# A change to a kernel

A Trainium2 kernel in raw Bass. Each change is traced through the code before it is run; then its result is given, and at the end why.

## The inputs

The reference program's inputs, by name, type and shape:

~~~text
x: float32 [8, 128, 128]
cond_1024: float32 [8, 128]
ctx_1024: float32 [8, 120, 128]
L0_xcond_w_ada: float32 [128, 1152]
L0_xcond_b_ada: float32 [1152]
L0_xcond_w_qkv: float32 [128, 384]
L0_xcond_b_qkv: float32 [384]
L0_xcond_w_so: float32 [128, 128]
L0_xcond_b_so: float32 [128]
L0_xcond_w_q: float32 [128, 128]
L0_xcond_b_q: float32 [128]
L0_xcond_w_kv: float32 [128, 256]
L0_xcond_b_kv: float32 [256]
L0_xcond_w_co: float32 [128, 128]
L0_xcond_b_co: float32 [128]
L0_xcond_w_m1: float32 [128, 1024]
L0_xcond_b_m1: float32 [1024]
L0_xcond_w_m2: float32 [512, 128]
L0_xcond_b_m2: float32 [128]
L1_xcond_W_mod: float32 [128, 768]
L1_xcond_b_mod: float32 [768]
L1_xcond_W_qkv: float32 [128, 384]
L1_xcond_b_qkv: float32 [384]
L1_xcond_W_proj: float32 [128, 128]
L1_xcond_b_proj: float32 [128]
L1_xcond_W_qc: float32 [128, 128]
L1_xcond_b_qc: float32 [128]
L1_xcond_W_kvc: float32 [128, 256]
L1_xcond_b_kvc: float32 [256]
L1_xcond_W_cproj: float32 [128, 128]
L1_xcond_b_cproj: float32 [128]
L1_xcond_W_mlp1: float32 [128, 512]
L1_xcond_b_mlp1: float32 [512]
L1_xcond_W_mlp2: float32 [512, 128]
L1_xcond_b_mlp2: float32 [128]
L2_xcond_Wq: float32 [128, 128]
L2_xcond_bq: float32 [128]
L2_xcond_Wkv: float32 [128, 256]
L2_xcond_bkv: float32 [256]
L2_xcond_Wp: float32 [128, 128]
L2_xcond_bp: float32 [128]
L2_xcond_Wss_q: float32 [128, 256]
L2_xcond_bss_q: float32 [256]
L2_xcond_Wss_kv: float32 [128, 256]
L2_xcond_bss_kv: float32 [256]
L3_xcond_ln1_w: float32 [256, 128]
L3_xcond_ln1_b: float32 [256]
L3_xcond_ln2_w: float32 [256, 128]
L3_xcond_ln2_b: float32 [256]
L3_xcond_ln3_w: float32 [256, 128]
L3_xcond_ln3_b: float32 [256]
L3_xcond_qkv_w: float32 [384, 128]
L3_xcond_sa_out_w: float32 [128, 128]
L3_xcond_q_w: float32 [128, 128]
L3_xcond_k_w: float32 [128, 128]
L3_xcond_v_w: float32 [128, 128]
L3_xcond_ca_out_w: float32 [128, 128]
L3_xcond_ffn_w1: float32 [512, 128]
L3_xcond_ffn_b1: float32 [512]
L3_xcond_ffn_w2: float32 [128, 512]
L3_xcond_ffn_b2: float32 [128]
~~~

## The kernel

This version passes the check below. Parts that the changes do not touch are left out, as marked.

~~~python
from contextlib import ExitStack
import numpy as np
import concourse.bass as bass
from concourse import mybir
F32 = mybir.dt.float32
BF16 = mybir.dt.bfloat16
ALU = mybir.AluOpType
ACT = mybir.ActivationFunctionType
AX = mybir.AxisListType.X
B, L, C, LC = 8, 128, 128, 120
H = 16
D = C // H
G = 4
J = H // G
SHIFT = 32
# ... lines 16 to 21 stand in the diff
NMOD = len(MODS)
NVEC = 2 * NMOD + GATED
class Blk:
    def __init__(self, kind, name, mod=None, eps=1e-6, windows=1, ctx=None, rope=False, bias=True, gate=None, act=None):
        self.kind, self.name, self.mod, self.eps, self.windows = kind, name, mod, eps, windows
        self.ctx, self.rope, self.bias, self.gate, self.act = ctx, rope, bias, gate, act
        self.attn = kind != "mlp"
        self.keys = LC if ctx is not None else L
BLOCKS = [
    Blk("soft", "sa0", mod=0, windows=2, gate=0),
    Blk("topk", "xa0", mod=1, ctx=0, gate=1),
    Blk("mlp", "ml0", mod=2, gate=2, act=ACT.Silu),
    Blk("soft", "sa1", mod=3, gate=3),
    Blk("soft", "xa1", ctx=1),
# ... lines 36 to 41 left out
NBLK = len(BLOCKS)
BIASED = [n for n, k in enumerate(BLOCKS) if k.bias and k.attn]
# ... lines 44 to 55 left out
for _k in BLOCKS:
    for _w, _n in ((("q", 1), ("k", 1), ("v", 1), ("o", 1)) if _k.attn
                   else (("b1", CH * (2 if _k.act == ACT.Silu else 1)), ("b2", 1))):
        if _k.bias:
# ... lines 60 to 68 stand in the diff
        def sem(name):
            return ctx.enter_context(nc.semaphore(name))
        def sems(name, n=G):
            return [sem(f"{name}{i}") for i in range(n)]
        bank_a = [ctx.enter_context(nc.psum_tensor(f"bank_a{i}", [128, 512], F32)) for i in range(2)]
        bank_b = [ctx.enter_context(nc.psum_tensor(f"bank_b{i}", [128, 512], F32)) for i in range(2)]
        bank_o = ctx.enter_context(nc.psum_tensor("bank_o", [128, 512], F32))
        bank_p = ctx.enter_context(nc.psum_tensor("bank_p", [128, 512], F32))
        bank_f = ctx.enter_context(nc.psum_tensor("bank_f", [128, 512], F32))
# ... lines 78 to 81 left out
        c_sb = sb("c_sb", [128, CTOT])
# ... lines 83 to 86 left out
        mods = sb("mods", [128, NVEC * B])
        bprime = sb("bprime", [128, NBLK])
        gbias = sb("gbias", [128, GATED * B])
# ... lines 90 to 95 left out
        cnorm = sb("cnorm", [LC, 2 * B * C])
        half_neg = sb("half_neg", [128, 2 * B])
        ident = c_sb[:, 0:128]
# ... lines 99 to 106 stand in the diff
        rstd = sb("rstd", [128, 2])
        xn = [sb(f"xn{i}", [128, C]) for i in range(2)]
        ht = [sb(f"ht{i}", [128, L]) for i in range(2)]
        cslot = [sb(f"cslot{i}", [128, LC]) for i in range(2)]
# ... lines 111 to 120 stand in the diff
        mres = sb("mres", [128, H])
        mparts = sb("mparts", [128, 3 * H], BF16)
        mt = sb("mt", [128, L], BF16)
        pt = [sb(f"pt{i}", [128, 512]) for i in range(2)]
        ot = sb("ot", [128, 2 * L])
        rec = sb("rec", [128, H])
# ... lines 127 to 136 left out
        x_in, w_in, small_in, wmod_in, ctx_in = sem("x_in"), sems("w_in", 5), sem("small_in"), sem("wmod_in"), sem("ctx_in")
        silu_c, consts_made, pads_zero, pads_made = sem("silu_c"), sem("consts_made"), sem("pads_zero"), sem("pads_made")
        mods_mm, mods_add, mods_made, bp_mm, bp_made = (
            sem("mods_mm"), sem("mods_add"), sem("mods_made"), sem("bp_mm"), sem("bp_made"))
        gb_made = sem("gb_made")
        c_stat, c_aggr, c_eps, c_rstd, c_norm, c_tr, c_out = (
# ... lines 143 to 151 stand in the diff
        t8_done, tmr_done, t16_done, s3_done, mask_done, p_done = (
            sems("t8_done"), sems("tmr_done"), sems("t16_done"), sems("s3_done"), sems("mask_done"), sems("p_done"))
        b_done, pt_done, pv_done = sems("b_done"), sems("pt_done"), sems("pv_done", G - 1)
        o_done, o_free = sem("o_done"), sem("o_free")
        otn_done, rec_done, on_done, ont_done, ontc_done = (
            sem("otn_done"), sem("rec_done"), sem("on_done"), sem("ont_done"), sem("ontc_done"))
        y_done, yt_done, yb_done, xadd_done = sem("y_done"), sem("yt_done"), sem("yb_done"), sem("xadd_done")
        act_done, hid_done = sem("act_done"), sem("hid_done")
        stored = sem("stored")
        def before(n, *kinds):
# ... lines 162 to 167 stand in the diff
            return before(n, "soft")
        def topk_(n):
# ... lines 170 to 176 left out
        class At:
            def __init__(self, eng, n, c, i=None, held=None):
                self.eng, self.n, self.c, self.i, self.held = eng, n, c, i, held
                self.k, self.u = BLOCKS[n], c % 2
            def value(self, scale, add):
                if self.i is None:
                    return scale * self.c + add
                key = (scale, scale * self.c + add)
                if key not in self.held:
                    self.held[key] = self.eng.snap(self.i * (2 * scale) + key[1])
                    self.eng.compute_val(self.held[key])
                return self.held[key]
            def span(self, width, at=0):
                return bass.ds(self.value(width, at), width)
# ... lines 191 to 202 stand in the diff
        def pipeline(eng, step):
# ... lines 204 to 220 stand in the diff
        def bcol(k, what, at=0):
            c = BCOL[k.name, what] + at
            return b_sb[:, c:c + 1]
        def heads4(ap, n):
            return ap.rearrange("p (j n) -> p j n", n=n)
# ... lines 226 to 231 left out
        def _(sp):
# ... lines 233 to 236 left out
            sp.dma_start(wmod_sb[:], wmod).then_inc(wmod_in, 16)
            sp.dma_start(ctx_sb[0][:], ctx_t).then_inc(ctx_in, 16)
            sp.dma_start(ctxn_sb[:].rearrange("p (b c) -> p b c", b=B), ctx_n.rearrange("b s c -> s b c")).then_inc(ctx_in, 16)
            lo = 0
# ... lines 241 to 248 stand in the diff
        @block.gpsimd
        def _(pool):
# ... lines 251 to 256 stand in the diff
                for t in vpad:
                    last = nc.gpsimd.memset(t[:].rearrange("p (g r) -> p g r", g=G)[:, :, 64 * j + 32 + j:64 * j + 33 + j], 1.0)
# ... lines 259 to 274 left out
            def rstd_of(a):
                u = a.u
                a.wait(aggr_done, all_(a.n), carry=(pads_made, 1))
                a.wait(xn_done, all_(a.n), 2, carry=(pads_made, 1))
                nc.gpsimd.tensor_scalar(vareps[:, u:u + 1], mv[:, 2 * u + 1:2 * u + 2], a.k.eps, None, ALU.add).then_inc(eps_done, 1)
                a.wait(eps_done, all_(a.n))
                nc.gpsimd.tensor_tensor(rstd[:, u:u + 1], vareps[:, u:u + 1], half_neg[:, 0:1], ALU.pow).then_inc(rstd_done, 1)
            def context_of(a):
                if a.k.ctx is None:
                    return
                if a.k.ctx and a.first:
                    pool.wait_ge(c_out, 10)
                if a.k.ctx == 0 and a.first:
# ... lines 288 to 308 stand in the diff
                for g in range(G):
                    cols = slice(g * J * LC, (g + 1) * J * LC)
                    a.wait(s3_done[g], topk_(a.n), carry=(pads_made, 1))
                    nc.gpsimd.tensor_scalar(s3[:, cols], s3[:, cols], TAKEN, None, ALU.is_le).then_inc(mask_done[g], 1)
                    a.wait(mask_done[g], topk_(a.n))
# ... lines 314 to 329 stand in the diff
        @block.scalar
        def _(sc):
            sc.dma_start(x_sb[0:L - SHIFT, :].rearrange("p (b c) -> p b c", b=B), x[:, SHIFT:L, :].rearrange("b t c -> t b c")).then_inc(x_in, 16)
            sc.dma_start(x_sb[L - SHIFT:L, :].rearrange("p (b c) -> p b c", b=B), x[:, 0:SHIFT, :].rearrange("b t c -> t b c")).then_inc(x_in, 16)
# ... lines 334 to 349 left out
            def modulate(a):
                a.wait(xnt_done, all_(a.n))
                a.wait(proj_done, all_(a.n), 2)
                if a.k.mod is None:
                    nc.scalar.activation(ht[a.u][:], bank_p[:, 0:L], ACT.Copy).then_inc(ht_done, 1)
# ... lines 355 to 371 stand in the diff
                    for j in range(J):
                        last = nc.scalar.activation(
                            dst[rows, :].rearrange("p (g r) -> p g r", g=G)[:, :, 72 * j:72 * j + D],
                            bank_m[rows, 128:256].rearrange("p (g j d) -> p g j d", g=G, j=J)[:, :, j, :], ACT.Copy)
                last.then_inc(v_done, 1)
# ... lines 377 to 429 left out
            def heads_out(a):
                if not a.k.attn:
                    return
                a.wait(ont_done, attn_(a.n))
                nc.scalar.activation(ont[:], bank_f[:, 0:L], ACT.Copy).then_inc(ontc_done, 1)
            def branch_out(a):
                if not a.k.attn:
# ... lines 437 to 456 stand in the diff
                if done is not None:
                    branch_out(done)
                if attn:
# ... lines 460 to 465 stand in the diff
            pipeline(sc, step)
        @block.vector
        def _(ve):
            ve.wait_ge(small_in, 64)
# ... lines 470 to 485 left out
            for e in range(2):
                for b in range(B):
                    last = nc.vector.tensor_scalar(
                        cnorm[:, (e * B + b) * C:(e * B + b + 1) * C], ctxn_sb[:, b * C:(b + 1) * C], cmv[:, 2 * b:2 * b + 1],
# ... lines 490 to 499 stand in the diff
                nc.vector.bn_aggr(mv[:, 2 * u:2 * u + 2], stat[:, 6 * u:6 * u + 6]).then_inc(aggr_done, 1)
            def normalise(a):
                u = a.u
                a.wait(rstd_done, all_(a.n))
                a.wait(xnt_done, all_(a.n), 2)
                nc.vector.tensor_scalar(xn[u][:], x_sb[:, a.span(C)], mv[:, 2 * u:2 * u + 1], rstd[:, u:u + 1],
                                        ALU.subtract, ALU.mult).then_inc(xn_done, 1)
            def rotate(a):
                if not (a.k.attn and a.k.rope):
                    return
# ... lines 510 to 516 stand in the diff
                last.then_inc(ropec_done, 1)
                for at, m, c, s in parts:
                    last = nc.vector.tensor_tensor(ropes[:, at:at + m], bank_p[:, 256 + at:256 + at + m], c_sb[:, CCOL[s]:CCOL[s] + m], ALU.mult)
# ... lines 520 to 527 stand in the diff
                a.wait(mparts_done, soft_(a.n), 1)
                nc.vector.tensor_reduce(nmax[:, g * J:(g + 1) * J], heads4(bank_a[g % 2][:, 0:J * n], n), AX, ALU.max,
                                        negate=True).then_inc(a_free[g], 1)
            def split(a):
                base = soft_(a.n)
# ... lines 533 to 566 left out
            def row_stage(a, g):
                if a.k.kind == "soft":
                    maximum(a, g)
                elif a.k.kind == "topk":
                    take_top(a, g)
            def divide(a):
                if not a.k.attn:
                    return
                a.wait(otn_done, attn_(a.n))
# ... lines 576 to 582 stand in the diff
            def add(a):
                a.wait(yb_done, all_(a.n))
                nc.vector.tensor_tensor(x_sb[:, a.span(C)], x_sb[:, a.span(C)], bank_f[:, 0:C], ALU.add).then_inc(xadd_done, 1)
            def hidden_gate(a):
# ... lines 587 to 590 left out
                for c in range(CH):
                    last = nc.vector.scalar_tensor_tensor(
# ... lines 593 to 634 stand in the diff
            pe.wait_ge(wmod_in, 16)
            pe.wait_ge(silu_c, 1)
            for v in range(NVEC):
                m = v % NMOD if v < 2 * NMOD else v - 2 * NMOD
                src = cond_sb if MODS[m].startswith("L3") else scond_sb
                last = nc.tensor.matmul(bank_p[:, v * B:(v + 1) * B], wmod_sb[:, v * C:(v + 1) * C], src[:], start=True, stop=True)
            last.then_inc(mods_mm, 1)
            for i in range(4):
                if i % 2 == 0:
                    pe.wait_ge(c_norm, i // 2 + 1)
                bank = (bank_b[0], bank_b[1], bank_o, bank_f)[i]
                for r in range(4):
# ... lines 647 to 660 stand in the diff
                if a.first:
                    if a.n and BLOCKS[a.n - 1].attn:
                        pe.wait_ge(qk_done, attn_(a.n))
# ... lines 664 to 670 stand in the diff
                a.wait(ht_done, all_(a.n))
# ... lines 672 to 682 stand in the diff
                        pe.wait_ge(mt_done, soft_(a.n))
                elif k.kind == "soft":
                    a.wait(mt_done, soft_(a.n), 1)
                nc.tensor.matmul(bank_m[0:n, 128:256], src, w(k, "v"), start=True, stop=True).then_inc(proj_done, 1)
            def scores_by_row(a, g):
                u, k = a.u, a.k
# ... lines 689 to 703 stand in the diff
                    return
                a.wait(mparts_done, soft_(a.n), carry=(consts_made, 1))
                a.wait(v_done, attn_(a.n), carry=(consts_made, 1))
                nc.tensor.transpose(bank_m[0:3 * H, 0:L // 2].bitcast(BF16), mparts[:], identb[:]).then_inc(mpt_done, 1)
            def scores_by_key(a, g):
# ... lines 709 to 713 left out
                if k.kind == "topk":
                    a.wait(p_done[g], topk_(a.n))
                    for j in range(J):
                        h = g * J + j
                        last = nc.tensor.transpose(bank[0:LC, j * L:(j + 1) * L], pn[:, h * LC:(h + 1) * LC], ident)
                    last.then_inc(b_done[g], 1)
# ... lines 720 to 740 stand in the diff
                n = k.keys
                q = L // k.windows
                a.wait(pt_done[g], attn_(a.n))
# ... lines 744 to 754 left out
                last.then_inc(pv_done[g] if g < G - 1 else o_done, 1)
            def sums_back(a):
# ... lines 757 to 765 stand in the diff
            def heads_back(a):
                if not a.k.attn:
# ... lines 768 to 770 left out
            def project_out(a):
# ... lines 772 to 774 left out
                nc.tensor.matmul(bank_f[:, 0:L], w(a.k, "o"), ont[:], start=True, stop=True).then_inc(y_done, 1)
            def branch_back(a):
                if a.k.attn:
# ... lines 778 to 784 stand in the diff
                    return
                u, k = a.u, a.k
                a.wait(ht_done, all_(a.n))
# ... lines 788 to 799 left out
            def down(a):
# ... lines 801 to 805 left out
                src = hid[u] if k.act == ACT.Silu else act[u]
                a.wait(o_free, all_(a.n), 1)
# ... lines 808 to 827 stand in the diff
                if done is not None:
# ... lines 829 to 846 stand in the diff
                if rows:
                    scores_by_row(nxt, 2)
                    scores_by_row(nxt, 3)
# ... lines 850 to 868 stand in the diff
def kernel(**inputs):
    import concourse.bacc as bacc
    from concourse.bass_utils import run_bass_kernel_spmd
    a = {k: np.asarray(v) for k, v in inputs.items()}
    def l0(s): return a["L0_xcond_" + s]
    def l1(s): return a["L1_xcond_" + s]
    def l2(s): return a["L2_xcond_" + s]
    def l3(s): return a["L3_xcond_" + s]
    def cut(m, i): return m[..., i * C:(i + 1) * C]
# ... lines 878 to 882 left out
    wmod = np.concatenate([cut(m[0], i) for m, i in scales + shifts + gates], axis=1)
    bmod = np.stack([cut(m[1], i) for m, i in scales + shifts + gates], axis=1)
# ... lines 885 to 908 stand in the diff
    arrays = {
        "x": a["x"], "cond_t": a["cond_1024"].T, "ctx_n": ctx, "ctx_t": ctx.transpose(2, 0, 1).reshape(C, B * LC),
        "wmod": wmod, "bmod": bmod, "wts": np.concatenate([m for k in BLOCKS for m in w[k.name]], axis=1),
        "bias": np.stack([v for k in BLOCKS for v in bs[k.name]], axis=1), "consts": shape_constants(),
    }
    arrays = {f"in_{k}": np.ascontiguousarray(v) for k, v in arrays.items()}
# ... lines 915 to 920 stand in the diff
~~~

## The check

Each version is built for the chip and then run in the instruction-level simulator with its race detector on. The run must end, and the outputs must be finite and agree with the reference within bounds. A version can fail by a data race, a semaphore race, a deadlock, NaN or inf, wrong values, a read of memory that it has not written, or a refusal by the build. The simulator fills memory that was never written with NaN and refuses most reads of bytes that still belong to an earlier tile.

## Change 1, to the kernel above

~~~diff
--- before.py
+++ after.py
@@ -16,6 +16,11 @@
 HID = 512
 CH = HID // C
 SCALE = float(D) ** -0.5
+S = H // 2
+R = 2 * D
+PARTS = 3
+Q_SLOTS = [(0, 3, 1), (0, 3, 1), (0, 2, 1)]
+K_SLOTS = [(0, 1, 3), (1, 1, 3), (2, 1, 2)]
 TAKEN = -3.0e38
 MODS = ["L0a", "L0c", "L0m", "L1a", "L1m", "L2q", "L2kv", "L31", "L32", "L33"]
 GATED = 5
@@ -60,9 +65,9 @@
             BCOL[_k.name, _w] = _at
             _at += _n
 BTOT = _at
-CCOL = {"ident": 0, "headmask": 128, "sel": 132, "cos": 148, "sin": 276, "cosc": 404, "sinc": 524, "groupmask": 644}
-CTOT = CCOL["groupmask"] + G
-def build(nc, x, cond_t, ctx_n, ctx_t, wmod, bmod, wts, bias, consts, out):
+CCOL = {"ident": 0, "headmask": 128, "sel": 130, "cos": 146, "sin": 274, "cosc": 402, "sinc": 522}
+CTOT = 642
+def build(nc, x, cond_t, ctx_n, ctx_t, wmod, bmod, wts, bias, consts, out, scratch):
     with ExitStack() as ctx:
         def sb(name, shape, dt=F32):
             return ctx.enter_context(nc.sbuf_tensor(name, shape, dt))
@@ -99,8 +104,7 @@
         identb = sb("identb", [128, 128], BF16)
         selcol = c_sb[:, CCOL["sel"]:CCOL["sel"] + H]
         sel = sb("sel", [128, H * 128], BF16)
-        headmask = c_sb[:, CCOL["headmask"]:CCOL["headmask"] + J]
-        groupmask = c_sb[:, CCOL["groupmask"]:CCOL["groupmask"] + G]
+        headmask = [c_sb[:, CCOL["headmask"] + j:CCOL["headmask"] + j + 1] for j in range(2)]
         stat = sb("stat", [128, 2 * 6])
         mv = sb("mv", [128, 2 * 2])
         vareps = sb("vareps", [128, 2])
@@ -111,10 +115,11 @@
         qk = [sb(f"qk{i}", [128, 2 * L]) for i in range(2)]
         ropec = sb("ropec", [128, 2 * L])
         ropes = sb("ropes", [128, 2 * L])
-        qbd = [sb(f"qbd{i}", [128, J * L]) for i in range(2)]
-        kbd = [sb(f"kbd{i}", [128, J * L]) for i in range(2)]
-        qgr = [sb(f"qgr{i}", [128, G * L]) for i in range(2)]
-        kgr = [sb(f"kgr{i}", [128, G * L]) for i in range(2)]
+        parts = [sb(f"parts{i}", [128, PARTS * 2 * L], BF16) for i in range(2)]
+        pres = sb("pres", [128, 2 * L])
+        qst = [sb(f"qst{i}", [128, S * L], BF16) for i in range(2)]
+        kst = [sb(f"kst{i}", [128, S * L], BF16) for i in range(2)]
+        qbd = [sb(f"qbd{i}", [128, 2 * S * L], BF16) for i in range(2)]
         vpad = [sb(f"vpad{i}", [128, H * 64]) for i in range(2)]
         vwin = [[sb(f"vwin{w}_{i}", [128, H * 64]) for i in range(2)] for w in range(2)]
         nmax = sb("nmax", [128, H])
@@ -143,9 +148,11 @@
             sem("c_stat"), sem("c_aggr"), sem("c_eps"), sem("c_rstd"), sem("c_norm"), sem("c_tr"), sem("c_out"))
         st_done, aggr_done, eps_done, rstd_done, xn_done = (
             sem("st_done"), sem("aggr_done"), sem("eps_done"), sem("rstd_done"), sem("xn_done"))
-        xnt_done, ht_done, proj_done = sem("xnt_done"), sem("ht_done"), sem("proj_done")
+        xnt_done, ht_done, qkp_done, proj_done = sem("xnt_done"), sem("ht_done"), sem("qkp_done"), sem("proj_done")
+        ph_done, pr_done, pm_done, parts_done = sem("ph_done"), sem("pr_done"), sem("pm_done"), sem("parts_done")
+        parts_out, q_in, k_in = sems("parts_out", 2), sems("q_in", 2), sems("k_in", 2)
         ctx_copied, ropec_done, ropes_done = sem("ctx_copied"), sem("ropec_done"), sem("ropes_done")
-        qk_done, v_done, kbd_done, qbd_done = sem("qk_done"), sem("v_done"), sem("kbd_done"), sem("qbd_done")
+        qk_done, v_done, qbd_done = sem("qk_done"), sem("v_done"), sem("qbd_done")
         a_done, a_free = sems("a_done"), sems("a_free")
         m1_done, r1_done, m2_done, mparts_done = sem("m1_done"), sem("r1_done"), sem("m2_done"), sem("mparts_done")
         mpt_done, mt_done = sem("mpt_done"), sem("mt_done")
@@ -162,6 +169,8 @@
             return B * sum(k.kind in kinds for k in BLOCKS[:n])
         def all_(n):
             return B * n
+        def xadd_(n):
+            return all_(n) + 1
         def attn_(n):
             return before(n, "soft", "topk")
         def soft_(n):
@@ -191,12 +200,20 @@
             def one(self, at):
                 return bass.ds(self.value(1, at), 1)
             def wait(self, semaphore, base, back=0, carry=None):
-                if self.i is None and base + self.c + 1 - back <= 0:
-                    return
-                value = self.value(1, base + 1 - back)
+                count = self.count(base, back)
                 if carry and self.i is not None:
                     self.eng.wait_ge(*carry)
-                self.eng.wait_ge(semaphore, value)
+                self.wait_count(semaphore, count)
+            def count(self, base, back=0):
+                return self.value(1, base + 1 - back)
+            def wait_count(self, semaphore, count):
+                if self.i is not None or count > 0:
+                    self.eng.wait_ge(semaphore, count)
+            def wait_dma(self, semaphores, base, dmas, back=0):
+                self.wait_count(semaphores[self.u], self.count_dma(base, dmas, back))
+            def count_dma(self, base, dmas, back=0):
+                unit = 16 * dmas
+                return self.value(unit // 2, unit * (base // 2 + 1 - back // 2) - unit // 2 * self.u)
             @property
             def first(self):
                 return self.i is None and self.c == 0
@@ -204,17 +221,18 @@
             def fixed(n, c):
                 n, c = n + c // B, c % B
                 return At(eng, n, c) if 0 <= n < NBLK else None
-            step(None, None, fixed(0, 0), fixed(0, 1))
+            near = (-1, 0, 1, 2, 3)
+            for c in (-3, -2, -1):
+                step(*(fixed(0, c + d) for d in near))
             for n in range(NBLK):
-                for c in (0, 1):
-                    step(*(fixed(n, c + d) for d in (-1, 0, 1, 2)))
+                step(*(fixed(n, d) for d in near))
                 with eng.Fori(0, 2) as i:
-                    for c in (2, 3):
+                    for c in (1, 2):
                         held = {}
-                        step(*(At(eng, n, c + d, i, held) for d in (-1, 0, 1, 2)))
-                for c in (6, 7):
-                    step(*(fixed(n, c + d) for d in (-1, 0, 1, 2)))
-            step(fixed(NBLK, -1), None, None, None)
+                        step(*(At(eng, n, c + d, i, held) for d in near))
+                for c in (5, 6, 7):
+                    step(*(fixed(n, c + d) for d in near))
+            step(fixed(NBLK, -1), None, None, None, None)
         def w(k, what, n=C, at=0):
             c = WCOL[k.name, what] + at
             return w_sb[:, c:c + n]
@@ -241,8 +259,30 @@
             for s, hi in zip(w_in[1:], WSPLIT[1:]):
                 lo = WSPLIT[w_in.index(s) - 1]
                 sp.dma_start(w_sb[:, lo:hi], wts[:, lo:hi]).then_inc(s, 16)
+            part_of = [scratch[u].rearrange("p q f t -> f (p q) t") for u in range(2)]
+            def parts_to_slots(a):
+                if not a.k.attn:
+                    return
+                u, base = a.u, attn_(a.n)
+                made, used = a.count(base), a.count(base, 2)
+                out, read = a.count_dma(base, 1), a.count_dma(base, len(Q_SLOTS), 2)
+                a.wait_count(parts_done, made)
+                a.wait_count(q_in[u], read)
+                a.wait_count(k_in[u], read)
+                sp.dma_start(part_of[u], parts[u][:].rearrange("f (pq t) -> f pq t", t=L)).then_inc(parts_out[u], 16)
+                a.wait_count(parts_out[u], out)
+                for i, (tensor, slots, sem_in) in enumerate(((qst[u], Q_SLOTS, q_in[u]), (kst[u], K_SLOTS, k_in[u]))):
+                    a.wait_count((qbd_done, b_done[G - 1])[i], used)
+                    at = 0
+                    for first, n, times in slots:
+                        src = scratch[u][first:first + n, i].rearrange("p (r s) t -> p r (s t)", s=S)
+                        if times > 1:
+                            src = src.broadcast_to([times, R, S * L])
+                        sp.dma_start(tensor[at:at + n * times * R, :], src).then_inc(sem_in, 16)
+                        at += n * times * R
+            pipeline(sp, lambda done, now, nxt, aft, far: parts_to_slots(aft) if aft is not None else None)
             for b in range(B):
-                sp.wait_ge(xadd_done, all_(NBLK - 1) + b + 1)
+                sp.wait_ge(xadd_done, xadd_(NBLK - 1) + b + 1)
                 sp.dma_start(out[b, SHIFT:L, :], x_sb[0:L - SHIFT, b * C:(b + 1) * C]).then_inc(stored, 16)
                 sp.dma_start(out[b, 0:SHIFT, :], x_sb[L - SHIFT:L, b * C:(b + 1) * C]).then_inc(stored, 16)
             sp.wait_ge(stored, 2 * 16 * B)
@@ -251,6 +291,8 @@
             for t in vpad + vwin[0] + vwin[1]:
                 nc.gpsimd.memset(t[:], 0.0)
             nc.gpsimd.memset(mt[:], 0.0)
+            for t in qk:
+                nc.gpsimd.memset(t[:], 0.0)
             nc.gpsimd.memset(half_neg[:], -0.5).then_inc(pads_zero, 1)
             pool.wait_ge(pads_zero, 1)
             for j in range(J):
@@ -288,21 +330,23 @@
                     pool.wait_ge(ctx_in, 32)
                 a.wait(proj_done, all_(a.n), 2)
                 nc.gpsimd.tensor_copy(cslot[a.u][:], ctx_sb[a.k.ctx][:, a.span(LC)]).then_inc(ctx_copied, 1)
-            def head_blocks(a):
-                if not a.k.attn:
-                    return
-                u, n = a.u, a.k.keys
-                a.wait(qk_done, attn_(a.n))
-                a.wait(o_done, all_(a.n), 2)
-                def spread(dst, at, m, mask):
-                    return nc.gpsimd.tensor_tensor(
-                        heads4(dst[:, 0:4 * m], m), qk[u][:, None, at:at + m].broadcast_to([128, 4, m]),
-                        mask[:, :, None].broadcast_to([128, 4, m]), ALU.mult)
-                spread(qgr[u], 0, L, groupmask)
-                spread(kbd[u], L, n, headmask).then_inc(kbd_done, 1)
-                if a.k.kind == "soft":
-                    spread(kgr[u], L, n, groupmask)
-                    spread(qbd[u], 0, L, headmask).then_inc(qbd_done, 1)
+            def split_qk(a):
+                if not a.k.attn:
+                    return
+                u, base, n = a.u, attn_(a.n), 2 * L
+                high, middle, low = (parts[u][:, p * n:(p + 1) * n] for p in range(PARTS))
+                out = a.count_dma(base, 1, 2)
+                a.wait(qk_done, base, carry=(pads_made, 1))
+                if a.i is not None:
+                    pool.wait_ge(pads_made, 1)
+                a.wait_count(parts_out[u], out)
+                nc.gpsimd.tensor_copy(high, qk[u][:]).then_inc(ph_done, 1)
+                a.wait(ph_done, base)
+                nc.gpsimd.tensor_tensor(pres[:], qk[u][:], high, ALU.subtract).then_inc(pr_done, 1)
+                a.wait(pr_done, base, carry=(pads_made, 1))
+                nc.gpsimd.tensor_copy(middle, pres[:]).then_inc(pm_done, 1)
+                a.wait(pm_done, base)
+                nc.gpsimd.tensor_tensor(low, pres[:], middle, ALU.subtract).then_inc(parts_done, 1)
             def keep_top(a):
                 if a.k.kind != "topk":
                     return
@@ -314,16 +358,12 @@
                     a.wait(a_free[g], attn_(a.n))
                     a.wait(b_done[g], attn_(a.n), 1)
                     nc.gpsimd.tensor_tensor(pn[:, cols], ex[:, cols], s3[:, cols], ALU.mult).then_inc(p_done[g], 1)
-            def step(done, now, nxt, aft):
-                if now is None and nxt is not None:
-                    rstd_of(nxt)
-                    context_of(nxt)
+            def step(done, now, nxt, aft, far):
                 if aft is not None:
-                    rstd_of(aft)
-                if nxt is not None:
-                    head_blocks(nxt)
-                if aft is not None:
-                    context_of(aft)
+                    split_qk(aft)
+                if far is not None:
+                    rstd_of(far)
+                    context_of(far)
                 if nxt is not None:
                     keep_top(nxt)
             pipeline(pool, step)
@@ -355,17 +395,22 @@
                 else:
                     nc.scalar.activation(ht[a.u][:], bank_p[:, 0:L], ACT.Identity, bias=mods[:, a.one((NMOD + a.k.mod) * B)],
                                          scale=mods[:, a.one(a.k.mod * B)]).then_inc(ht_done, 1)
-            def qkv_out(a):
+            def qk_out(a):
+                if not a.k.attn or a.k.rope:
+                    return
+                u, n, k = a.u, a.k.keys, a.k
+                a.wait(qkp_done, attn_(a.n))
+                a.wait(parts_done, attn_(a.n), 2)
+                if a.first and a.n == 0:
+                    sc.wait_ge(pads_made, 1)
+                nc.scalar.activation(qk[u][:, 0:L], bank_p[:, 0:L], ACT.Identity, bias=bcol(k, "q"))
+                nc.scalar.activation(qk[u][:, L:L + n], bank_p[:, L:L + n], ACT.Identity, bias=bcol(k, "k")).then_inc(qk_done, 1)
+            def v_out(a):
                 if not a.k.attn:
                     return
                 u, n, k = a.u, a.k.keys, a.k
                 a.wait(proj_done, all_(a.n))
                 a.wait(o_done, all_(a.n), 2)
-                if a.first and a.n == 0:
-                    sc.wait_ge(pads_made, 1)
-                if not k.rope:
-                    nc.scalar.activation(qk[u][:, 0:L], bank_p[:, 0:L], ACT.Identity, bias=bcol(k, "q"))
-                    nc.scalar.activation(qk[u][:, L:L + n], bank_p[:, L:L + n], ACT.Identity, bias=bcol(k, "k")).then_inc(qk_done, 1)
                 for wd in range(k.windows):
                     rows = slice(64 * wd, 64 * wd + 64) if k.windows == 2 else slice(0, n)
                     dst = vwin[wd][u] if k.windows == 2 else vpad[u]
@@ -437,20 +482,21 @@
                     return
                 a.wait(y_done, attn_(a.n))
                 gated(a, yt[:], bank_f[:, 0:L]).then_inc(yt_done, 1)
-            def step(done, now, nxt, aft):
+            def step(done, now, nxt, aft, far):
                 attn = now is not None and now.k.attn
-                if nxt is not None:
-                    modulate(nxt)
+                if aft is not None:
+                    modulate(aft)
                 if attn:
                     maxima_out(now)
+                if aft is not None:
+                    qk_out(aft)
+                if attn:
                     weights_out(now, 0)
                 if nxt is not None:
-                    qkv_out(nxt)
+                    v_out(nxt)
                 if attn:
                     weights_out(now, 1)
                 if done is not None:
-                    if done.first and done.n == 0:
-                        sc.wait_ge(gb_made, 1)
                     heads_out(done)
                 if attn:
                     weights_out(now, 2)
@@ -460,6 +506,8 @@
                     weights_out(now, 3)
                 if now is not None:
                     result_out(now)
+                    if now.first and now.n == 0:
+                        sc.wait_ge(gb_made, 1)
                 if nxt is not None:
                     top_exp(nxt)
                     hidden_out(nxt)
@@ -490,10 +538,11 @@
                         crstd[:, e * B + b:e * B + b + 1], ALU.subtract, ALU.mult)
                 last.then_inc(c_norm, 1)
             ve.wait_ge(x_in, 32)
+            nc.vector.tensor_copy(rec[:, 0:1], ident[:, 0:1]).then_inc(xadd_done, 1)
             def stats(a):
                 u = a.u
                 if a.n:
-                    a.wait(xadd_done, all_(a.n - 1))
+                    a.wait(xadd_done, xadd_(a.n - 1))
                 a.wait(rstd_done, all_(a.n), 2)
                 nc.vector.bn_stats(stat[:, 6 * u:6 * u + 6], x_sb[:, a.span(C)]).then_inc(st_done, 1)
                 a.wait(st_done, all_(a.n), carry=(x_in, 32))
@@ -510,7 +559,7 @@
                 u, n, base = a.u, a.k.keys, rope_(a.n)
                 parts = [(0, L, "cos", "sin")]
                 parts.append((L, n, "cosc", "sinc") if a.k.ctx is not None else (L, n, "cos", "sin"))
-                a.wait(proj_done, all_(a.n))
+                a.wait(qkp_done, attn_(a.n))
                 a.wait(qk_done, attn_(a.n), 1)
                 for at, m, c, s in parts:
                     last = nc.vector.tensor_tensor(ropec[:, at:at + m], bank_p[:, at:at + m], c_sb[:, CCOL[c]:CCOL[c] + m], ALU.mult)
@@ -520,8 +569,17 @@
                 last.then_inc(ropes_done, 1)
                 a.wait(ropec_done, base)
                 a.wait(ropes_done, base)
-                a.wait(o_done, all_(a.n), 2)
+                a.wait(parts_done, attn_(a.n), 2)
                 nc.vector.tensor_tensor(qk[u][:, 0:L + n], ropec[:, 0:L + n], ropes[:, 0:L + n], ALU.add).then_inc(qk_done, 1)
+            def spread(a):
+                if not a.k.attn:
+                    return
+                u = a.u
+                a.wait_dma(q_in, attn_(a.n), len(Q_SLOTS))
+                a.wait(b_done[G - 1], attn_(a.n), 2)
+                for j in range(2):
+                    last = nc.vector.tensor_scalar(qbd[u][:, j * S * L:(j + 1) * S * L], qst[u][:], headmask[j], None, ALU.mult)
+                last.then_inc(qbd_done, 1)
             def maximum(a, g):
                 n = L // a.k.windows if a.k.ctx is None else LC
                 a.wait(a_done[g], attn_(a.n))
@@ -576,7 +634,6 @@
                 f = bank_f[:, 0:4 * 64].rearrange("p (g r) -> p g r", g=G)
                 nc.vector.reciprocal(rec[:].rearrange("p (g j) -> p g j", g=G), f[:, :, 32:36]).then_inc(rec_done, 1)
                 a.wait(rec_done, attn_(a.n))
-                a.wait(ont_done, attn_(a.n), 1)
                 nc.vector.tensor_tensor(
                     on[:].rearrange("p (g j d) -> p g j d", g=G, j=J), f[:, :, 0:32].rearrange("p g (j d) -> p g j d", d=D),
                     rec[:].rearrange("p (g j) -> p g j", g=G)[:, :, :, None].broadcast_to([128, G, J, D]), ALU.mult).then_inc(on_done, 1)
@@ -593,42 +650,40 @@
                         out=hid[u][:, c * L:(c + 1) * L], in0=bank_a[u][:, c * L:(c + 1) * L], scalar=bcol(a.k, "b1", CH + c),
                         in1=act[u][:, c * L:(c + 1) * L], op0=ALU.add, op1=ALU.mult)
                 last.then_inc(hid_done, 1)
-            def step(done, now, nxt, aft):
+            def attention_biases():
+                ve.wait_ge(bp_mm, 1)
+                for i, n in enumerate(BIASED):
+                    nc.vector.tensor_tensor(bprime[:, n:n + 1], bank_f[:, i:i + 1], bcol(BLOCKS[n], "o"), ALU.add)
+                for n, k in enumerate(BLOCKS):
+                    if not k.attn:
+                        last = nc.vector.tensor_copy(bprime[:, n:n + 1], bcol(k, "b2"))
+                last.then_inc(bp_made, 1)
+                ve.wait_ge(bp_made, 1)
+                for n, k in enumerate(BLOCKS):
+                    if k.gate is not None:
+                        gate = mods[:, (2 * NMOD + k.gate) * B:(2 * NMOD + k.gate + 1) * B]
+                        last = nc.vector.tensor_scalar(gbias[:, k.gate * B:(k.gate + 1) * B], gate, bprime[:, n:n + 1], None, ALU.mult)
+                last.then_inc(gb_made, 1)
+            def step(done, now, nxt, aft, far):
+                if now is not None and now.first and now.n == 0:
+                    attention_biases()
                 if done is not None:
                     divide(done)
-                if now is None and nxt is not None:
-                    stats(nxt)
-                    normalise(nxt)
+                if far is not None:
+                    stats(far)
                 if aft is not None:
-                    stats(aft)
-                if nxt is not None:
-                    rotate(nxt)
-                if aft is not None:
-                    normalise(aft)
-                if nxt is not None:
-                    row_stage(nxt, 0)
+                    rotate(aft)
+                if far is not None:
+                    normalise(far)
                 if done is not None:
                     add(done)
                 if nxt is not None:
-                    for g in range(1, G):
+                    spread(nxt)
+                    for g in range(G):
                         row_stage(nxt, g)
                     if nxt.k.kind == "soft":
                         split(nxt)
                     hidden_gate(nxt)
-                if now is None and nxt is not None:
-                    ve.wait_ge(bp_mm, 1)
-                    for i, n in enumerate(BIASED):
-                        nc.vector.tensor_tensor(bprime[:, n:n + 1], bank_f[:, i:i + 1], bcol(BLOCKS[n], "o"), ALU.add)
-                    for n, k in enumerate(BLOCKS):
-                        if not k.attn:
-                            last = nc.vector.tensor_copy(bprime[:, n:n + 1], bcol(k, "b2"))
-                    last.then_inc(bp_made, 1)
-                    ve.wait_ge(bp_made, 1)
-                    for n, k in enumerate(BLOCKS):
-                        if k.gate is not None:
-                            gate = mods[:, (2 * NMOD + k.gate) * B:(2 * NMOD + k.gate + 1) * B]
-                            last = nc.vector.tensor_scalar(gbias[:, k.gate * B:(k.gate + 1) * B], gate, bprime[:, n:n + 1], None, ALU.mult)
-                    last.then_inc(gb_made, 1)
             pipeline(ve, step)
         @block.tensor
         def _(pe):
@@ -647,14 +702,17 @@
                     at = (4 * i + r) * C
                     last = nc.tensor.transpose(bank[:, r * LC:(r + 1) * LC], cnorm[:, at:at + C], c_sb[0:LC, 0:LC])
                 last.then_inc(c_tr, 1)
-            for s in w_in:
-                pe.wait_ge(s, 16)
-            pe.wait_ge(c_out, 10)
-            for i, n in enumerate(BIASED):
-                last = nc.tensor.matmul(bank_f[:, i:i + 1], w(BLOCKS[n], "o"), bcol(BLOCKS[n], "v"), start=True, stop=True)
-            last.then_inc(bp_mm, 1)
+            pe.wait_ge(w_in[0], 16)
             pe.wait_ge(mods_made, 1)
             pe.wait_ge(consts_made, 1)
+            def rest_of_setup():
+                for s in w_in[1:]:
+                    pe.wait_ge(s, 16)
+                pe.wait_ge(c_out, 10)
+                for i, n in enumerate(BIASED):
+                    last = nc.tensor.matmul(bank_f[:, i:i + 1], w(BLOCKS[n], "o"), bcol(BLOCKS[n], "v"), start=True, stop=True)
+                last.then_inc(bp_mm, 1)
+                pe.wait_ge(bp_made, 1)
             def transpose_x(a):
                 a.wait(xn_done, all_(a.n))
                 a.wait(ht_done, all_(a.n), 1)
@@ -664,7 +722,7 @@
                 elif a.k.attn:
                     a.wait(qk_done, attn_(a.n), 1)
                 nc.tensor.transpose(bank_p[:, 0:L], xn[a.u][:], ident).then_inc(xnt_done, 1)
-            def project(a):
+            def project_qk(a):
                 if not a.k.attn:
                     return
                 u, k, n = a.u, a.k, a.k.keys
@@ -672,11 +730,17 @@
                 if k.ctx is not None:
                     a.wait(ctx_copied, cross_(a.n))
                 src = cslot[u][:, 0:n] if k.ctx is not None else ht[u][:]
-                nc.tensor.matmul(bank_p[:, 0:L], w(k, "q"), ht[u][:], start=True, stop=True)
-                nc.tensor.matmul(bank_p[:, L:L + n], w(k, "k"), src, start=True, stop=True)
+                last = nc.tensor.matmul(bank_p[:, 0:L], w(k, "q"), ht[u][:], start=True, stop=True)
+                last = nc.tensor.matmul(bank_p[:, L:L + n], w(k, "k"), src, start=True, stop=True)
                 if k.rope:
                     nc.tensor.matmul(bank_p[:, 256:256 + L], w(k, "qr"), ht[u][:], start=True, stop=True)
-                    nc.tensor.matmul(bank_p[:, 384:384 + n], w(k, "kr"), src, start=True, stop=True)
+                    last = nc.tensor.matmul(bank_p[:, 384:384 + n], w(k, "kr"), src, start=True, stop=True)
+                last.then_inc(qkp_done, 1)
+            def project_v(a):
+                if not a.k.attn:
+                    return
+                u, k, n = a.u, a.k, a.k.keys
+                src = cslot[u][:, 0:n] if k.ctx is not None else ht[u][:]
                 a.wait(v_done, attn_(a.n), 1)
                 if a.first:
                     if a.n:
@@ -689,15 +753,18 @@
                 nw = k.windows
                 n = L // nw if k.ctx is None else LC
                 if g == 0:
-                    a.wait(kbd_done, attn_(a.n))
+                    a.wait(qbd_done, attn_(a.n))
+                    a.wait_dma(k_in, attn_(a.n), len(K_SLOTS))
                 if a.first and g == 0 and a.n and BLOCKS[a.n - 1].act == ACT.Silu:
                     pe.wait_ge(hid_done, mlp_(a.n))
                 a.wait(a_free[g - 2], attn_(a.n), 0 if g >= 2 else 1)
                 for wd in range(nw):
-                    out_rows = slice(64 * wd, 64 * wd + 64) if nw == 2 else slice(0, L)
-                    rhs = heads4(kbd[u][:, 0:J * k.keys], k.keys)[:, :, wd * n:(wd + 1) * n]
-                    queries = qgr[u][:, g * L + out_rows.start:g * L + out_rows.stop]
-                    last = nc.tensor.matmul(bank_a[g % 2][out_rows, 0:J * n], queries, rhs, start=True, stop=True)
+                    rows = slice(64 * wd, 64 * wd + 64) if nw == 2 else slice(0, L)
+                    for j in range(J):
+                        s, hj = g * 2 + j // 2, j % 2
+                        last = nc.tensor.matmul(
+                            bank_a[g % 2][rows, j * n:(j + 1) * n], qbd[u][:, (hj * S + s) * L + rows.start:(hj * S + s) * L + rows.stop],
+                            kst[u][:, s * L + wd * n:s * L + wd * n + n], start=True, stop=True)
                 last.then_inc(a_done[g], 1)
             def maxima_in(a):
                 if a.k.kind != "soft":
@@ -720,21 +787,25 @@
                     return
                 nw = k.windows
                 n, q = (L // nw if k.ctx is None else LC), L // nw
-                if g == 0:
-                    a.wait(qbd_done, soft_(a.n))
                 for wd in range(nw):
-                    out_rows = slice(n * wd, n * wd + n)
-                    rhs = heads4(qbd[u][:], L)[:, :, wd * q:(wd + 1) * q]
-                    nc.tensor.matmul(bank[out_rows, 0:J * q], kgr[u][:, g * k.keys + n * wd:g * k.keys + n * wd + n], rhs,
-                                     start=True, stop=False, skip_group_check=True)
+                    for s in (2 * g, 2 * g + 1):
+                        queries = qbd[u][:].rearrange("p (j s t) -> p j s t", j=2, s=S)[:, :, s, wd * q:(wd + 1) * q]
+                        at = s % 2 * 2 * q
+                        nc.tensor.matmul(bank[n * wd:n * wd + n, at:at + 2 * q], kst[u][:, s * L + n * wd:s * L + n * wd + n], queries,
+                                         start=True, stop=False, skip_group_check=True)
+            def less_maxima(a, g):
+                k = a.k
+                if k.kind == "topk":
+                    return
+                nw = k.windows
+                n, q = (L // nw if k.ctx is None else LC), L // nw
                 if g == 0:
                     a.wait(mt_done, soft_(a.n), carry=(consts_made, 1))
                 for wd in range(nw):
-                    out_rows = slice(n * wd, n * wd + n)
                     for j in range(J):
                         h = g * J + j
-                        last = nc.tensor.matmul(bank[out_rows, j * q:(j + 1) * q], sel[:, h * 128:h * 128 + n], mt[:, wd * q:(wd + 1) * q],
-                                                start=False, stop=True, skip_group_check=True)
+                        last = nc.tensor.matmul(bank_b[g % 2][n * wd:n * wd + n, j * q:(j + 1) * q], sel[:, h * 128:h * 128 + n],
+                                                mt[:, wd * q:(wd + 1) * q], start=False, stop=True, skip_group_check=True)
                 last.then_inc(b_done[g], 1)
             def weigh(a, g):
                 u, k = a.u, a.k
@@ -757,9 +828,7 @@
                 if not a.k.attn:
                     return
                 a.wait(o_free, all_(a.n))
-                a.wait(xadd_done, all_(a.n), 1)
-                if a.first and a.n == 0:
-                    pe.wait_ge(bp_made, 1)
+                a.wait(xadd_done, xadd_(a.n), 1)
                 for i in range(2):
                     last = nc.tensor.transpose(bank_f[:, i * L:(i + 1) * L], ot[:, i * L:(i + 1) * L], ident)
                 last.then_inc(otn_done, 1)
@@ -778,7 +847,7 @@
                     a.wait(yt_done, attn_(a.n))
                 else:
                     a.wait(o_free, all_(a.n))
-                    a.wait(xadd_done, all_(a.n), 1)
+                    a.wait(xadd_done, xadd_(a.n), 1)
                 nc.tensor.transpose(bank_f[:, 0:C], yt[:], ident).then_inc(yb_done, 1)
             def hidden(a):
                 if a.k.attn:
@@ -808,20 +877,28 @@
                 for c in range(CH):
                     last = nc.tensor.matmul(bank_o[:, 0:L], w(k, "w2", C, c * C), src[:, c * L:(c + 1) * L], start=(c == 0), stop=(c == CH - 1))
                 last.then_inc(o_done, 1)
-            def step(done, now, nxt, aft):
+            def step(done, now, nxt, aft, far):
                 attn = now is not None and now.k.attn
                 rows = nxt is not None and nxt.k.attn
-                if nxt is not None:
-                    transpose_x(nxt)
+                if aft is not None:
+                    transpose_x(aft)
+                if now is not None and now.first and now.n == 0:
+                    rest_of_setup()
+                if attn:
+                    scores_by_key(now, 0)
                 if done is not None:
                     sums_back(done)
                 if attn:
                     maxima_in(now)
-                    scores_by_key(now, 0)
+                    scores_by_key(now, 1)
+                if aft is not None:
+                    project_qk(aft)
+                if attn:
+                    less_maxima(now, 0)
                 if nxt is not None:
-                    project(nxt)
-                if attn:
-                    scores_by_key(now, 1)
+                    project_v(nxt)
+                if attn:
+                    less_maxima(now, 1)
                     weigh(now, 0)
                 elif now is not None:
                     down(now)
@@ -829,18 +906,18 @@
                     heads_back(done)
                 if attn:
                     scores_by_key(now, 2)
+                    less_maxima(now, 2)
                     weigh(now, 1)
                 if done is not None:
                     project_out(done)
                 if attn:
                     scores_by_key(now, 3)
-                if rows:
-                    scores_by_row(nxt, 0)
-                if attn:
+                    less_maxima(now, 3)
                     weigh(now, 2)
                 if done is not None:
                     branch_back(done)
                 if rows:
+                    scores_by_row(nxt, 0)
                     scores_by_row(nxt, 1)
                 if attn:
                     weigh(now, 3)
@@ -850,19 +927,20 @@
                 elif nxt is not None:
                     hidden(nxt)
             pipeline(pe, step)
+FEATURES = np.array([D * (2 * s + r // D) + r % D for r in range(R) for s in range(S)])
 def shape_constants():
     c = np.zeros((128, CTOT), np.float32)
     p = np.arange(128)
     c[:, 0:128] = np.eye(128)
-    c[p, CCOL["headmask"] + p // D % J] = 1.0
-    c[p, CCOL["groupmask"] + p // (D * J)] = 1.0
+    c[p, CCOL["headmask"] + p % R // D] = 1.0
     r = np.arange(3 * H)
     c[r, CCOL["sel"] + r % H] = 1.0
     half = D // 2
     inv = (1.0 / np.float32(10000.0) ** (np.arange(half, dtype=np.float32) / np.float32(half))).astype(np.float32)
-    sign = np.where(p % D < half, -1.0, 1.0).astype(np.float32)[:, None]
+    feature = FEATURES % D
+    sign = np.where(feature < half, -1.0, 1.0).astype(np.float32)[:, None]
     for cs, sn, pos in (("cos", "sin", (np.arange(L) + SHIFT) % L), ("cosc", "sinc", np.arange(LC))):
-        ang = pos.astype(np.float32)[None, :] * inv[p % half][:, None]
+        ang = pos.astype(np.float32)[None, :] * inv[feature % half][:, None]
         c[:, CCOL[cs]:CCOL[cs] + len(pos)] = np.cos(ang)
         c[:, CCOL[sn]:CCOL[sn] + len(pos)] = np.sin(ang) * sign
     return c
@@ -885,24 +963,29 @@
     swap = (np.arange(C) // D) * D + (np.arange(C) + D // 2) % D
     def down(m): return m.reshape(CH, C, C).transpose(1, 0, 2).reshape(C, HID)
     def cols(v): return list(v.reshape(-1, C))
+    def biases(v, n):
+        return [u[FEATURES] if i < n else u for i, u in enumerate(cols(v))]
+    def spread(m, n, extra=slice(None)):
+        return np.concatenate([cut(m, i)[:, extra][:, FEATURES] if i < n else cut(m, i) for i in range(m.shape[1] // C)], axis=1)
+    qkv3 = l3("qkv_w").T
     w = {
-        "sa0": [cut(l0("w_qkv"), 0), cut(l0("w_qkv"), 1), cut(l0("w_qkv"), 2), l0("w_so")],
-        "xa0": [l0("w_q"), l0("w_kv"), l0("w_co")],
+        "sa0": [spread(l0("w_qkv"), 2), l0("w_so")],
+        "xa0": [spread(l0("w_q"), 1), spread(l0("w_kv"), 1), l0("w_co")],
         "ml0": [l0("w_m1"), down(l0("w_m2"))],
-        "sa1": [l1("W_qkv"), l1("W_proj")],
-        "xa1": [l1("W_qc"), l1("W_kvc"), l1("W_cproj")],
+        "sa1": [spread(l1("W_qkv"), 2), l1("W_proj")],
+        "xa1": [spread(l1("W_qc"), 1), spread(l1("W_kvc"), 1), l1("W_cproj")],
         "ml1": [l1("W_mlp1"), down(l1("W_mlp2"))],
-        "xa2": [l2("Wq"), l2("Wkv"), l2("Wp")],
-        "sa3": [cut(l3("qkv_w").T, 0), cut(l3("qkv_w").T, 1), cut(l3("qkv_w").T, 0)[:, swap], cut(l3("qkv_w").T, 1)[:, swap],
-                cut(l3("qkv_w").T, 2), l3("sa_out_w").T],
-        "xa3": [l3("q_w").T, l3("k_w").T, l3("q_w").T[:, swap], l3("k_w").T[:, swap], l3("v_w").T, l3("ca_out_w").T],
+        "xa2": [spread(l2("Wq"), 1), spread(l2("Wkv"), 1), l2("Wp")],
+        "sa3": [spread(qkv3[:, 0:2 * C], 2), spread(qkv3[:, 0:2 * C], 2, swap), cut(qkv3, 2), l3("sa_out_w").T],
+        "xa3": [spread(l3("q_w").T, 1), spread(l3("k_w").T, 1), spread(l3("q_w").T, 1, swap), spread(l3("k_w").T, 1, swap),
+                l3("v_w").T, l3("ca_out_w").T],
         "ml3": [l3("ffn_w1").T, down(l3("ffn_w2").T)],
     }
     bs = {
-        "sa0": cols(l0("b_qkv")) + cols(l0("b_so")), "xa0": cols(l0("b_q")) + cols(l0("b_kv")) + cols(l0("b_co")),
-        "ml0": cols(l0("b_m1")) + cols(l0("b_m2")), "sa1": cols(l1("b_qkv")) + cols(l1("b_proj")),
-        "xa1": cols(l1("b_qc")) + cols(l1("b_kvc")) + cols(l1("b_cproj")), "ml1": cols(l1("b_mlp1")) + cols(l1("b_mlp2")),
-        "xa2": cols(l2("bq")) + cols(l2("bkv")) + cols(l2("bp")), "sa3": [], "xa3": [],
+        "sa0": biases(l0("b_qkv"), 2) + cols(l0("b_so")), "xa0": biases(l0("b_q"), 1) + biases(l0("b_kv"), 1) + cols(l0("b_co")),
+        "ml0": cols(l0("b_m1")) + cols(l0("b_m2")), "sa1": biases(l1("b_qkv"), 2) + cols(l1("b_proj")),
+        "xa1": biases(l1("b_qc"), 1) + biases(l1("b_kvc"), 1) + cols(l1("b_cproj")), "ml1": cols(l1("b_mlp1")) + cols(l1("b_mlp2")),
+        "xa2": biases(l2("bq"), 1) + biases(l2("bkv"), 1) + cols(l2("bp")), "sa3": [], "xa3": [],
         "ml3": cols(l3("ffn_b1")) + cols(l3("ffn_b2")),
     }
     ctx = a["ctx_1024"]
@@ -915,6 +998,7 @@
     nc = bacc.Bacc("TRN2", target_bir_lowering=False, num_devices=1)
     args = [nc.dram_tensor(k, v.shape, mybir.dt.from_np(v.dtype), kind="ExternalInput").ap() for k, v in arrays.items()]
     args.append(nc.dram_tensor("out_0", (B, L, C), F32, kind="ExternalOutput").ap())
+    args.append(nc.dram_tensor("scratch", (2, PARTS, 2, C, L), BF16, kind="Internal").ap())
     build(nc, *args)
     r = run_bass_kernel_spmd(nc, [arrays], core_ids=[0])
     return r.results[0]["out_0"]
~~~

### Trace

1. Hunks in diff order.
 - Constants S, R, PARTS, Q_SLOTS, K_SLOTS; smaller CCOL; a `scratch` argument.
 - `headmask` becomes two columns and `groupmask` goes.
 - `kbd/qgr/kgr` go; `parts`, `pres`, `qst`, `kst` and a bf16 `qbd` arrive.
 - New semaphores `qkp_done`, `ph/pr/pm/parts_done`, `parts_out`, `q_in`, `k_in`; `xadd_` adds one.
 - `wait` is split into count helpers; `pipeline` gains `far` and three lead-in steps.
 - sp: `parts_to_slots`. pool: `qk` memsets and `split_qk`. scalar: `qk_out`/`v_out`, with `gb_made` moved.
 - vector: `spread`, `attention_biases`; one wait leaves `divide`.
 - PE: `rest_of_setup`, `project_qk/v`, per-pair score matmuls, `less_maxima`.
 - Host: features permuted by `FEATURES`; a DRAM tensor `scratch`.

2. Pipeline indices. Lead-in c=-3 gives far=0; c=-2 gives aft=0, far=1; c=-1 gives nxt=0, aft=1, far=2. In a block, the fixed step 0 has done=(n-1,7), now=0, far=3. The loop has c=1,2 and i=0,1, so now=1..4 and far=4..7. Fixed steps 5..7 finish, with far=(n+1,0..2). Every item is visited once in each role. `first` needs `i is None and c == 0`: now, nxt, aft and far meet item 0 in fixed steps, while done meets it inside the loop. The two visible done-side uses of `first`, for `gb_made` and `bp_made`, were moved to now. Other done-side bodies are partly left out.

3. DMA counts. `count_dma` is unit*((c-u)/2 + base/2 + 1 - back/2). With one DMA and base 0: c=0 gives 16, c=2 gives 32, c=6 gives 64; back 2 at c=0 gives 0, which is skipped. With three DMAs: 48, 96, ..., 192. Could two items share one count in flight? sp waits for `q_in[u]` and `k_in[u]` at `read`, the full count of item c-2, before writing `scratch[u]`, so all six earlier reads have landed. The Trainium skill's DMA page says that only the full increment means landed data; all these waits ask for full multiples.

4. Reuse of the new buffers. `parts[u]` is rewritten after `parts_out[u]` for c-2. `qst[u]` waits for `qbd_done` of c-2, and `kst[u]` for `b_done[G - 1]` of c-2, which follows the row and key matmuls in PE order. `qbd[u]` is rewritten after `b_done[G - 1]` of c-2. `qk[u]` waits for `parts_done` of c-2. `pres` for c+1 is written after `ph_done` of c+1, a later instruction of the same pool than the `low` that reads `pres` for c. These close.

5. First reads. `split_qk` reads all 256 columns of `qk`, but a context block fills only 128+120. The new memsets precede `pads_zero`, and the first writer waits for `pads_made`. Columns 248..255 hold zeros or finite leftovers and no matmul takes them as keys. `kst` and `qst` rows: 48+48+32=128, so all are filled.

6. Slot arithmetic. Q rows hold h,m,l,h,m,l,h,m and K rows h,h,h,m,m,m,l,l: eight of nine products, the smallest absent. `FEATURES` puts head 2s+r//8, dimension r%8 at row r*8+s, and the "(r s)" view sends it to partition r, block s. `headmask` by p%16//8 picks hj. Row scores use s=2g+j//2, hj=j%2, which is head 4g+j. Correct.

7. Removed `ont_done` wait in `divide`: `on` is read by PE in `heads_back` of c-1, and `divide(c)` waits for `otn_done`, a later PE transpose. The Trainium skill's TensorE page gives matmuls in-order completion, so this closes.

8. Setup order. Vector waits for `bp_mm` at the start of step 0; PE reaches `rest_of_setup` after `transpose_x(2)`, whose `xn_done` comes from vector in lead-in step -1. Scalar waits for `gb_made` after its step-0 work. No cycle shows. PE now starts after `w_in[0]` alone and reads the sa0 q, k and v weights in the lead-in. Whether the first split covers them depends on WSPLIT, which is left out.

9. Written bits in `scores_by_row`. Four matmuls with `start=True, stop=True` go to separate columns of `bank_a[g % 2]`. Does a later start harm an earlier column? It clears bits, not data, and nothing accumulates afterwards. This closes.

10. Written bits in `scores_by_key`, soft blocks. The old code issued one `start=True, stop=False` matmul per window over all J*q columns, then the `sel` matmuls with `start=False`. The new code has `for s in (2 * g, 2 * g + 1)`, each with `start=True, stop=False`, at `at = s % 2 * 2 * q`. Take sa1 (q=128), g=0:
 - s=0 writes columns 0..255 of `bank_b[0]`; their bits are set.
 - s=1 writes columns 256..511 with `start=True`. The Trainium skill's PSUM page states that such a matmul clears the bits of the whole 2 KiB bank on the quadrants it writes. Columns 0..255 keep data but lose their bits; only 256..511 end set.
 - `less_maxima(now, 0)` issues `start=False` for j=0..3 at columns j*128. For j=2 and j=3 the bits are set and the negated maximum is added. For j=0 and j=1 the bits are clear, so the first write overwrites the score.

11. Does the window case escape? sa0 has q=64, n=64: window 0 uses quadrants 0-1 and window 1 quadrants 2-3, so windows do not disturb each other. Within each window, s=2g+1 still clears columns 0..127, the heads j=0 and j=1. `skip_group_check=True` silences a check and changes no bit. For xa1, n=120 covers all four quadrants and behaves like sa1. This recurs in every g, middle and last item included.

12. Consequence. For half the heads of every soft block the exponent argument has no score in it, only the maximum term, equal for all keys. The weights are then uniform over keys for each query. `ot` divided by the sum gives a plain average of v: finite for moderate maxima, but not softmax attention.

13. Weighing. Semaphores, slot reuse and head indexing close on quoted lines; the WSPLIT coverage stays open in unseen lines. The cleared bits in step 10 are certain on every schedule, as both matmuls sit in PE program order. The run is expected to finish, with finite outputs that miss the reference.

Verdict before the run: it gives wrong values (chance of passing: 12 in 100).

### Result

The version produced NaN or inf.

~~~text
NonfiniteError: dt.float32@bank_b0_set:[[512, 120], [1, 512]]_acted has 120 nonfinite elements, 0.1953125%
~~~

## Trying a fix

Step 10 found this. `bank_b0` by 120 partitions by 512 columns is a context soft block's group 0 or 2. 120 nonfinite of 61440 fits one query of one cleared head: without its score, a strongly negative maximum, negated, likely overflows the exponential for all 120 keys.

~~~diff
--- before.py
+++ after.py
@@ -793,5 +793,5 @@
                         at = s % 2 * 2 * q
                         nc.tensor.matmul(bank[n * wd:n * wd + n, at:at + 2 * q], kst[u][:, s * L + n * wd:s * L + n * wd + n], queries,
-                                         start=True, stop=False, skip_group_check=True)
+                                         start=(s % 2 == 0), stop=False, skip_group_check=True)
             def less_maxima(a, g):
                 k = a.k
~~~

The even `s` clears the bank's bits on the window's quadrants; the odd `s` finds its own columns clear, overwrites them and keeps the even half's bits. Every `sel` matmul then adds. Windows stay on separate quadrants, and counts and space are unchanged. What remains is a hidden second fault in the rope blocks, or a close top-k choice changed by the three-part bf16 scores, which the nonfinite stop could have masked. Chance of passing: 85 in 100.

The patched version passed the check.

The run confirms the repair in the simulator; the patched version was not run on a chip. The patch cures the fault: one start per window and group leaves the bits of all four heads set when the `sel` matmuls add. It gives up no overlap and no part of the change. The second fault that the forecast allowed for did not show. That a strongly negative maximum caused the overflow stays likely, since `weights_out` is left out.

## Why change 1 failed

The PSUM page that step 10 cites gives the rule: a `first_mm` matmul clears the written-bits of its whole bank on the quadrants it writes, and a later matmul without it overwrites wherever a bit is clear.

Before the change, one `start=True` matmul per window covered all `J * q` columns, so no second start came before the `sel` matmuls. After the change, by the same page, a chip would also get wrong data, with no error (not run).

The trace in hindsight. Steps 10 and 11 reached the cause. Step 12 made its finite result conditional on "moderate maxima", a condition that it did not check. Step 13 dropped the condition and expected "finite outputs", which the run refuted, and the verdict of wrong values named the wrong kind of failure.

The negated maximum exists to bound the exponent. `negate=True` in `maximum` turns a strongly negative row maximum into a large positive number. Once the score is gone, nothing cancels it. An fp32 exponential overflows near 88.7; if the activation applies `SCALE` of about 0.354, whose use is in lines left out, a row maximum below about -250 is enough. The printed code sets no such bound on the scores. Overflow was therefore open, and it would be met at the activation, before any comparison with the reference. The input magnitudes are not printed, so the code alone did not make it certain.

The `WSPLIT` question in step 8 concerns lines that the patched version shares, and that version passed.

To carry over. When one accumulating PSUM matmul is split into several in the same bank and quadrants, check that no `start=True` comes there while an earlier piece still has a matmul to add. If the lost term was what bounded an exponential's argument, weigh overflow before wrong values.
